# A change to a kernel

A Trainium2 kernel in raw Bass. Each change is traced through the code before it is run; then its result is given, and at the end why.

## The inputs

The reference program's inputs, by name, type and shape:

~~~text
x: float32 [4, 256, 512]
ctx_4096: float32 [4, 64, 512]
g_xattn: float32 [2]
g_ffn: float32 [2]
L0_xattn_Wq: float32 [512, 4096]
L0_xattn_bq: float32 [4096]
L0_xattn_Wkv: float32 [512, 2048]
L0_xattn_bkv: float32 [2048]
L0_xattn_Wo: float32 [4096, 512]
L0_xattn_bo: float32 [512]
L0_ffn_w_gate_up: float32 [2752, 512]
L0_ffn_w_down: float32 [512, 1376]
L1_xattn_Wq: float32 [512, 4096]
L1_xattn_Wk: float32 [512, 1024]
L1_xattn_Wv: float32 [512, 1024]
L1_xattn_Wo: float32 [4096, 512]
L1_xattn_q_norm_w: float32 [128]
L1_xattn_k_norm_w: float32 [128]
L1_ffn_base_W: float32 [512, 512]
L1_ffn_gate_W: float32 [28, 512]
L1_ffn_lora_A: float32 [28, 8, 512]
L1_ffn_lora_B: float32 [28, 512, 8]
~~~

## The kernel

This version passes the check below. Parts that the changes do not touch are left out, as marked.

~~~python
import concourse.bass as bass
from concourse import mybir
from contextlib import ExitStack
F32 = mybir.dt.float32
F32R = mybir.dt.float32r
ALU = mybir.AluOpType
ACT = mybir.ActivationFunctionType
AX = mybir.AxisListType
PART = 128
BATCH, SEQ, HID = 4, 256, 512
CTX = 64
CH = HID // PART
NT = BATCH * SEQ // PART
HD = 128
NKV = 8
GH = 4
INNER = 1376
IC = 11
# ... lines 19 to 24 left out
KVW = CH * 2 * HD
QW = GH * HID
def f(ap):
    return ap.bitcast(F32)
# ... lines 29 to 43 left out
class LayerNorm:
    def __init__(self, k, sem):
        self.k = k
        self.stats, self.mv, self.ms, self.rstd, self.xn, self.turned, self.hi_done, self.split = (
            sem("ln_" + n) for n in ("stats", "mv", "ms", "rstd", "xn", "turned", "hi", "split"))
    def dve_stats(self, dve, c, t):
        k, m = self.k, NT * c + t
        dve.bn_stats(k.ln_st[:, t, :], k.x[:, t, :]).then_inc(self.stats, 1)
        dve.wait_ge(self.stats, m + 1)
        dve.bn_aggr(k.ln_mv[:, t, :], k.ln_st[:, t, :]).then_inc(self.mv, 1)
    def pool_rstd(self, pool, c, t):
        k, m = self.k, NT * c + t
        pool.wait_ge(self.mv, m + 1)
        pool.tensor_scalar(k.ln_rs[:, t:t + 1], k.ln_mv[:, t, 1:2], LN_EPS, None, ALU.add).then_inc(self.ms, 1)
        pool.wait_ge(self.ms, m + 1)
        pool.tensor_tensor(k.ln_rs[:, t:t + 1], k.ln_rs[:, t:t + 1], k.minus_half[:, 0:1], ALU.pow).then_inc(self.rstd, 1)
    def dve_norm(self, dve, c, t):
        k, m = self.k, NT * c + t
        dve.wait_ge(self.rstd, m + 1)
        if m >= 2:
            dve.wait_ge(self.turned, m - 1)
        dve.tensor_scalar(k.xn_tok[:, t % 2, :], k.x[:, t, :], k.ln_mv[:, t, 0:1], k.ln_rs[:, t:t + 1],
                          ALU.subtract, ALU.mult).then_inc(self.xn, 1)
    def pe_turn(self, pe, c, t, bank):
        k, m = self.k, NT * c + t
        pe.wait_ge(self.xn, m + 1)
        if m >= 2:
            pe.wait_ge(self.split, m - 1)
        for i in range(CH):
            last = pe.transpose(bank[:, i * PART:(i + 1) * PART], k.xn_tok[:, t % 2, i * PART:(i + 1) * PART], k.ident[:, :])
        last.then_inc(self.turned, 1)
    def act_hi(self, act, c, t, bank):
        k, m = self.k, NT * c + t
        act.wait_ge(self.turned, m + 1)
        act.activation(k.xnT[0][:, :, t * PART:(t + 1) * PART], bank.rearrange("p (c q) -> p c q", c=CH),
                       ACT.Copy).then_inc(self.hi_done, 1)
    def dve_lo(self, dve, c, t, bank):
        k, m = self.k, NT * c + t
# ... lines 82 to 110 stand in the diff
        sem(n) for n in ("ident0", "ident", "gates", "gbo", "ctx_hi", "ctx_lo", "bo_added"))
    kv_in, q_in, o_in, kv_hi, q_hi, o_hi, kv_lo, q_lo, o_lo, bqr_hi, bqr_lo, bias_in, bqk_zero = (
        sem("a0_" + n) for n in ("kv_in", "q_in", "o_in", "kv_hi", "q_hi", "o_hi", "kv_lo", "q_lo", "o_lo",
                                 "bqr_hi", "bqr_lo", "bias_in", "bqk_zero"))
    prep_full, prep_hi, prep_free, s_full, s_max, nb_ready, p_exp, p_rec, p_ready, pt_full, pt_hi, pt_lo, o_full, x_done = (
        sem("a0_" + n) for n in ("prep_full", "prep_hi", "prep_free", "s_full", "s_max", "nb", "p_exp", "p_rec",
                                 "p_ready", "pt_full", "pt_hi", "pt_lo", "o_full", "x_done"))
# ... lines 118 to 129 left out
    s_bank, pt_bank, o_bank = [k.bank[3], k.bank[4]], k.bank[5], [k.bank[6], k.bank[7]]
    raw = {"kv": k.raw_kv, "q": k.raw_q, "o": k.raw_o}
    wts = {"kv": k.w_kv, "q": k.w_q, "o": k.w_o}
    width = {"kv": KVW, "q": QW, "o": QW}
# ... lines 134 to 144 left out
    def ln_bank(t):
        return k.bank[t % 2]
    def spread(stat):
        return stat.unsqueeze(2).to_broadcast([PART, GH, CTX])
    def sync(sp):
        sp.dma_start(k.xn_tok[:, :, :].rearrange("p a b -> p (a b)"), k.d["ctxT"]).then_inc(in_ctx, 16)
        for kind in ("kv", "q", "o"):
            sp.dma_start(raw[kind][:, :], k.d["w0" + kind][0:PART, :]).then_inc(arrived[kind], 16)
# ... lines 153 to 155 left out
        sp.dma_start(k.gate_raw[:, :], k.d["gates"].to_broadcast([PART, 4])).then_inc(in_small, 16)
        sp.dma_start(k.bo[:, :], k.d["bo"].to_broadcast([PART, HID])).then_inc(in_small, 16)
        sp.dma_start(k.normw[:, :], k.d["normw"]).then_inc(in_small, 16)
        with sp.Fori(1, NKV) as g:
            for kind in ("kv", "q", "o"):
                sp.wait_ge(lo_of[kind], g * CONV[kind])
                sp.dma_start(raw[kind][:, :], k.d["w0" + kind][bass.ts(g, PART), :]).then_inc(arrived[kind], 16)
    def gpsimd(pool):
        def lo_piece(kind, g, i):
# ... lines 165 to 168 left out
            pool.tensor_tensor(wts[kind][1][:, s], raw[kind][:, s], f(wts[kind][0][:, s]), ALU.subtract).then_inc(lo_of[kind], 1)
        def bq_rows(g):
            pool.wait_ge(bqr_hi, g + 1)
            pool.tensor_tensor(by_head(k.bq_rep[1][:, :]), k.bias[:, 0:GH].unsqueeze(2).to_broadcast([PART, GH, 32]),
                               by_head(f(k.bq_rep[0][:, :])), ALU.subtract).then_inc(bqr_lo, 1)
        def body(g, nxt):
# ... lines 175 to 199 left out
        for t in range(NT):
            pool.wait_ge(ln.xn, t + 1)
# ... lines 202 to 208 left out
    def vector(dve):
        def conv(kind, g):
# ... lines 211 to 213 left out
            dve.tensor_copy(wts[kind][0][:, :], raw[kind][:, 0:width[kind]]).then_inc(hi_of[kind], 1)
# ... lines 215 to 218 left out
        def own_lo(kind, pieces):
            dve.wait_ge(hi_of[kind], 1)
            dve.tensor_tensor(wts[kind][1][:, :], raw[kind][:, 0:width[kind]], f(wts[kind][0][:, :]),
                              ALU.subtract).then_inc(lo_of[kind], pieces)
        def prep(base, fill):
# ... lines 224 to 236 left out
            else:
                _, h, pr = fill
# ... lines 239 to 243 left out
        def x_add(g, t):
            dve.wait_ge(o_full, NT * g + t + 1)
            dve.scalar_tensor_tensor(out=k.x[:, t, :], in0=o_bank[t % 2], scalar=k.gate[:, 0:1],
                                     in1=k.x[:, t, :], op0=ALU.mult, op1=ALU.add).then_inc(x_done, 1)
        def body(g, nxt):
            base = HEAD + FILLS * g
            for s in range(NT + 3):
                n = NT * g + s
                if s >= 4:
                    x_add(g, s - 4)
                    if not nxt:
                        dve.wait_ge(x_done, n - 3)
# ... lines 256 to 267 left out
                if 2 <= s < NT + 2:
                    t = s - 2
                    dve.wait_ge(pt_hi, n - 1)
                    dve.tensor_tensor(k.pT0[1][:, t % 2, :], pt_bank[:, 0:256], f(k.pT0[0][:, t % 2, :]),
                                      ALU.subtract).then_inc(pt_lo, 1)
# ... lines 273 to 284 left out
        dve.tensor_tensor(k.ctxT[1][:, :], ctx_raw, f(k.ctxT[0][:, :]), ALU.subtract).then_inc(ctx_lo, 1)
# ... lines 286 to 315 left out
        dve.wait_ge(x_done, NT * NKV)
# ... lines 317 to 321 left out
    def scalar(act):
        def prep(base, fill):
# ... lines 324 to 335 left out
            else:
                _, h, pr = fill
# ... lines 338 to 341 left out
        def body(g, nxt):
# ... lines 343 to 377 left out
    def tensor(pe):
        def prep(base, fill, g):
# ... lines 380 to 400 left out
            else:
                _, h, pr = fill
# ... lines 403 to 407 left out
        def body(g, first, nxt):
            base = HEAD + FILLS * g
            for s in range(NT + 3):
# ... lines 411 to 434 left out
                if s >= 3:
# ... lines 436 to 441 left out
                    if not (first and t < 2):
                        pe.wait_ge(x_done, n - 4)
# ... lines 444 to 455 left out
        for t in range(NT):
            ln.pe_turn(pe, 0, t, o_bank[t % 2])
        pe.wait_ge(ln.split, NT)
        body(0, True, True)
        with pe.Fori(1, NKV - 1) as g:
            body(g, False, True)
        body(NKV - 1, False, False)
        for t in range(NT - 3, NT):
            ln.pe_turn(pe, 1, t, ln_bank(t))
    run(nc, sync, gpsimd, vector, scalar, tensor)
def ffn0_buffers(k, scope, sb, pair):
    k.raw_gu1 = sb(scope, "raw_gu1", [CH * 2 * PART])
    k.w_gu = [pair(scope, f"w_gu{n}", [CH * 2 * PART]) for n in range(2)]
# ... lines 469 to 475 stand in the diff
    dn_hi, dn_lo = sem("f0_dn_hi"), sem("f0_dn_lo")
    gu_full, tanh_done, a_done, h_done = sem("f0_gu_full"), sem("f0_tanh"), sem("f0_a"), sem("f0_h")
    h_hi, h_lo, o_full, x_done = sem("f0_h_hi"), sem("f0_h_lo"), sem("f0_o_full"), sem("f0_x_done")
    STEPS = [(half, i) for half in range(2) for i in range(IC)]
# ... lines 480 to 485 stand in the diff
        full = min(i1, IC - 1) - i0
        out = [(slice(0, PART), i0, full)]
        if i1 == IC:
            out.append((slice(0, ILAST), IC - 1, 1))
        return out
    with nc.Block() as block:
        @block.sync
        def _(sp):
            def gu(n):
                _, i = STEPS[n]
                w = CH * 2 * width(i)
# ... lines 497 to 514 stand in the diff
                w = CH * 2 * width(STEPS[n][1])
# ... lines 516 to 539 stand in the diff
                w = CH * 2 * width(STEPS[n][1])
                dve.wait_ge(gu_in[n % 2], 16 * (n // 2 + 1))
                if n >= 2:
                    dve.wait_ge(gu_full, n - 1)
                dve.tensor_copy(k.w_gu[n % 2][0][:, 0:w], raws[n % 2][:, 0:w]).then_inc(gu_whi, 1)
            def dn(j):
                raw, i0, i1 = DN[j]
                dve.wait_ge(dn_in[j], 16 * len(dn_slices(i0, i1)))
                for rows, i, n in dn_slices(i0, i1):
                    last = dve.tensor_copy(k.w_dn[0][rows, i:i + n, :],
                                           raw[rows, (i - i0) * HID:(i - i0 + n) * HID].rearrange("p (n c) -> p n c", n=n))
                last.then_inc(dn_hi, 1)
            w_hi(0)
            w_hi(1)
# ... lines 554 to 561 stand in the diff
                                         op0=ALU.add, op1=ALU.mult).then_inc(a_done, 1)
                dve.wait_ge(a_done, n + 1)
                if n >= 2:
# ... lines 565 to 577 stand in the diff
                half, i = STEPS[n]
                p = slice(0, width(i))
                act.wait_ge(h_done, n + 1)
                act.activation(k.hT[0][p, i, :], k.f_h[p, n % 2, :], ACT.Copy).then_inc(h_hi, 1)
            for n, (half, i) in enumerate(STEPS):
                p = slice(0, width(i))
# ... lines 584 to 589 stand in the diff
                w, s = width(i), n % 2
                pe.wait_ge(gu_wlo, n + 1)
                if n >= 2:
                    pe.wait_ge(h_done, n - 1)
                wg = [v[:, 0:CH * 2 * w].rearrange("p (c n) -> p c n", c=CH) for v in k.w_gu[s]]
                for j, bank in enumerate((gate_bank[s], up_bank[s])):
                    for c in range(CH):
# ... lines 597 to 608 stand in the diff
                                pe.wait_ge(h_lo, IC * half + m + 1)
# ... lines 610 to 615 stand in the diff
    k.kT = pair(scope, "kT1", [BATCH, SEQ + CTX])
    k.v = pair(scope, "v1", [BATCH, 3, HD])
    k.pT = pair(scope, "pT1", [3, GH, SEQ])
    k.oT = pair(scope, "oT1", [GH, SEQ])
    k.q_raw, k.k_raw = sb(scope, "q_raw", [2, GH * HD]), sb(scope, "k_raw", [3, HD])
    k.p1 = sb(scope, "p1", [2, GH, SEQ + CTX])
# ... lines 622 to 628 stand in the diff
        "q_in", "kv_in", "o_in", "q_whi", "kv_whi", "o_whi", "q_wlo", "kv_wlo", "o_wlo")
    kv_full, kv_hi, kv_split, cx_full, cx_hi, cx_split = sems("kv_full", "kv_hi", "kv_split", "cx_full", "cx_hi", "cx_split")
    q_full, q_copied, pv_full, pv_hi, pv_split, d_full, x_added = sems(
        "q_full", "q_copied", "pv_full", "pv_hi", "pv_split", "d_full", "x_added")
    t_full, t_hi, t_split, kt_full, kt_hi, kt_split, qt_full, qt_hi, qt_split = sems(
        "t_full", "t_hi", "t_split", "kt_full", "kt_hi", "kt_split", "qt_full", "qt_hi", "qt_split")
    ssk_ready, rk_ms, rk_ready, k_scaled, ssq_ready, rq_ms, rq_ready = sems(
        "ssk", "rk_ms", "rk", "k_scaled", "ssq", "rq_ms", "rq")
# ... lines 637 to 643 stand in the diff
    flat = {"kv": [w[:, :, :].rearrange("p a b -> p (a b)") for w in k.w_kv],
            "q": [w[:, :, :].rearrange("p a b -> p (a b)") for w in k.w_q],
            "o": [w[:, :, :].rearrange("p a b -> p (a b)") for w in k.w_o]}
    cols = {"kv": CH * 2 * HD, "q": CH * GH * HD, "o": GH * HID}
    raw = {"kv": k.raw_kv, "q": k.raw_q, "o": k.raw_o}
# ... lines 649 to 654 left out
        name = kind if kind in ("kv", "cx") else f"{kind}{j}"
        return by[(y_start(b) + order.index(name)) % 2]
# ... lines 657 to 662 stand in the diff
        tile, hp = PAIRS[j]
        return slice(tile * GH + 2 * hp, tile * GH + 2 * hp + 2)
    def loop(eng, body, tail):
        body(0, True, True)
        with eng.Fori(1, NKV - 1) as g:
            body(g, False, True)
        body(NKV - 1, False, False)
        tail(NKV * BATCH)
    with nc.Block() as block:
        @block.sync
        def _(sp):
            for kind, src in (("kv", "w1kv"), ("q", "w1q"), ("o", "w1o")):
                sp.dma_start(raw[kind][:, 0:cols[kind]], k.d[src][0:PART, :]).then_inc(arrived[kind], 16)
            with sp.Fori(1, NKV) as g:
                for kind, src in (("o", "w1o"), ("kv", "w1kv"), ("q", "w1q")):
                    sp.wait_ge(wlo[kind], g * CONV[kind])
                    sp.dma_start(raw[kind][:, 0:cols[kind]], k.d[src][bass.ts(g, PART), :]).then_inc(arrived[kind], 16)
        @block.gpsimd
        def _(pool):
            def w_lo(kind, g):
                n = cols[kind] // CONV[kind]
                pool.wait_ge(whi[kind], g + 1)
                for i in range(CONV[kind]):
                    s = slice(i * n, (i + 1) * n)
                    pool.tensor_tensor(flat[kind][1][:, s], raw[kind][:, s], f(flat[kind][0][:, s]),
                                       ALU.subtract).then_inc(wlo[kind], 1)
            def body(g, first, nxt):
                for b in range(BATCH):
                    n = BATCH * g + b
                    pool.wait_ge(ssk_ready, n + 1)
# ... lines 693 to 704 stand in the diff
            pool.memset(f(k.v[0][64:PART, :, 2, :]), 0.0)
            pool.memset(f(k.v[1][64:PART, :, 2, :]), 0.0)
            pool.memset(f(k.pT[0][64:PART, 2, :, :]), 0.0)
            pool.memset(f(k.pT[1][64:PART, 2, :, :]), 0.0).then_inc(pad_zero, 1)
            pool.wait_ge(pad_zero, 1)
            pool.memset(k.rms_eps[:, :], HD * RMS_EPS)
# ... lines 711 to 717 stand in the diff
                dve.wait_ge(arrived[kind], 16 * g + 16)
                dve.tensor_copy(flat[kind][0][:, :], raw[kind][:, 0:cols[kind]]).then_inc(whi[kind], 1)
            def t_lo(n, b, j):
                hp, kt = divmod(j, 3)
                p = slice(0, 64 if kt == 2 else PART)
                dve.wait_ge(t_hi, 6 * (n - 1) + j + 1)
                dve.tensor_tensor(k.pT[1][p, kt, 2 * hp:2 * hp + 2, :],
                                  x_bank(b, "t", j)[p, :].rearrange("p (h q) -> p h q", h=2),
                                  f(k.pT[0][p, kt, 2 * hp:2 * hp + 2, :]), ALU.subtract).then_inc(t_split, 1)
            def pv_lo(n, b, hp):
                dve.wait_ge(pv_hi, 2 * (n - 1) + hp + 1)
                dve.tensor_tensor(k.oT[1][:, 2 * hp:2 * hp + 2, :],
                                  y_bank(b, "pv", hp)[:, :].rearrange("p (h q) -> p h q", h=2),
                                  f(k.oT[0][:, 2 * hp:2 * hp + 2, :]), ALU.subtract).then_inc(pv_split, 1)
            def x_add(n, b, j):
                t = 2 * ((b - 1) % BATCH) + j
                dve.wait_ge(d_full, 2 * (n - 1) + j + 1)
                dve.scalar_tensor_tensor(out=k.x[:, t, :], in0=y_bank(b, "d", j)[:, :], scalar=k.gate[:, 1:2],
                                         in1=k.x[:, t, :], op0=ALU.mult, op1=ALU.add).then_inc(x_added, 1)
# ... lines 737 to 761 left out
            def body(g, first, nxt):
                for b in range(BATCH):
# ... lines 764 to 766 left out
                    dve.tensor_tensor(k.v[1][:, b, 0:2, :], bank[:, :, HD:2 * HD], f(k.v[0][:, b, 0:2, :]),
                                      ALU.subtract).then_inc(kv_split, 1)
                    if b % 2 == 0:
                        dve.wait_ge(cx_hi, 2 * g + b // 2 + 1)
                        for i in range(2):
                            last = dve.tensor_tensor(k.v[1][0:64, b + i, 2, :],
                                                     y_bank(b, "cx")[64 * i:64 * i + 64, HD:2 * HD],
                                                     f(k.v[0][0:64, b + i, 2, :]), ALU.subtract)
                        last.then_inc(cx_split, 1)
                    nk = 3 if b % 2 == 0 else 2
                    for i in range(nk):
# ... lines 778 to 783 stand in the diff
                    dve.wait_ge(rk_ready, n + 1)
                    for i in range(nk):
# ... lines 786 to 791 left out
                    q_squares(n, b, 1)
                    if prev:
# ... lines 794 to 799 stand in the diff
                                                    in1=f(k.kT[0][:, b, 0:SEQ]), op0=ALU.mult, op1=ALU.subtract)
                    if b % 2 == 0:
                        last = dve.scalar_tensor_tensor(
                            out=k.kT[1][:, b:b + 2, SEQ:KEYS], in0=bank[:, SEQ:SEQ + 128].rearrange("p (b k) -> p b k", b=2),
                            scalar=k.qkw[:, 0:1], in1=f(k.kT[0][:, b:b + 2, SEQ:KEYS]), op0=ALU.mult, op1=ALU.subtract)
                    last.then_inc(kt_split, 1)
                    for tile in range(2):
                        dve.wait_ge(qt_hi, 2 * n + tile + 1)
                        dve.tensor_tensor(k.qT[1][:, tile, :, :],
                                          x_bank(b, "q", tile)[:, :].rearrange("p (h q) -> p h q", h=GH),
                                          f(k.qT[0][:, tile, :, :]), ALU.subtract).then_inc(qt_split, 1)
                        if prev and tile == 0:
                            pv_lo(n, b, 1)
                    if b == BATCH - 1 and nxt:
                        w_hi("kv", g + 1)
                    row_max(n, 0)
                    row_max(n, 1)
# ... lines 817 to 822 stand in the diff
                    scale_p(n, 1)
                    if prev:
                        x_add(n, b, 1)
                    row_max(n, 3)
                    scale_p(n, 2)
                    scale_p(n, 3)
# ... lines 829 to 841 stand in the diff
            loop(dve, body, tail)
        @block.scalar
        def _(act):
            def t_evac(n, b, j):
                hp, kt = divmod(j, 3)
                p = slice(0, 64 if kt == 2 else PART)
# ... lines 848 to 854 left out
            def body(g, first, nxt):
                for b in range(BATCH):
# ... lines 857 to 892 left out
                    for j, (tile, hp) in enumerate(PAIRS):
                        act.wait_ge(nb_ready, 4 * n + j + 1)
                        for h in (2 * hp, 2 * hp + 1):
                            i = tile * GH + h
                            last = act.activation(k.p1[:, tile, h, :], s_pair(j)[:, h % 2, :], ACT.Exp,
# ... lines 898 to 908 stand in the diff
        def _(pe):
            def turn(n, b, j, alone=False):
# ... lines 911 to 917 stand in the diff
                elif j == 3 or alone and j == 2:
                    pe.wait_ge(t_split, 6 * (n - 1) + j - 1)
                rows = 64 if kt == 2 else PART
                for hh in range(2):
                    for tile in range(2):
                        last = pe.transpose(x_bank(b, "t", j)[0:rows, (2 * hh + tile) * PART:(2 * hh + tile + 1) * PART],
                                            k.p1[:, tile, 2 * hp + hh, kt * PART:kt * PART + rows], k.ident[:, :])
                last.then_inc(t_full, 1)
            def p_v(n, b, hp, alone=False):
                pb = (b - 1) % BATCH
# ... lines 928 to 940 left out
            def scores(n, b, j):
# ... lines 942 to 944 left out
                if hp == 0:
                    pe.wait_ge(qt_split, 2 * n + tile + 1)
# ... lines 947 to 952 left out
            def body(g, first, nxt):
                for b in range(BATCH):
# ... lines 955 to 958 left out
                    if deep:
                        pe.wait_ge(x_added, 2 * (n - 2) + 1)
# ... lines 961 to 967 left out
                    if deep:
                        pe.wait_ge(x_added, 2 * (n - 2) + 2)
# ... lines 970 to 1001 left out
                    for tile in range(2):
# ... lines 1003 to 1005 left out
                        elif prev:
# ... lines 1007 to 1011 left out
                        if prev and tile == 0:
# ... lines 1013 to 1018 stand in the diff
                        out(n, b, 0)
# ... lines 1020 to 1023 left out
            def tail(n):
                for j in range(6):
                    turn(n, 0, j, alone=True)
# ... lines 1027 to 1034 stand in the diff
    k.w_base, k.w_ag, k.w_b = pair(scope, "w_base", [CH, HID]), pair(scope, "w_ag", [CH, 256]), pair(scope, "w_b", [2, HID])
    k.ag = sb(scope, "ag", [2, 256])
# ... lines 1037 to 1042 left out
def ffn1_phase(nc, k, sem):
    def sems(*names):
        return [sem("f1_" + n) for n in names]
    w_in, b_in, ag_in, base_hi, ag_hi, b_hi, w_lo, pad = sems("w_in", "b_in", "ag_in", "base_hi", "ag_hi", "b_hi", "w_lo", "pad")
    ag_full, ag_out, o_full, t_full, t_hi, t_lo, x_done, stored = sems(
# ... lines 1048 to 1050 left out
    o_bank, ag_bank, t_bank = k.bank[0:3], k.bank[3:5], k.bank[5:7]
    with nc.Block() as block:
        @block.sync
        def _(sp):
            sp.dma_start(k.raw_kv[:, 0:CH * (LR + NEXP)], k.d["w_ag"]).then_inc(ag_in, 16)
            sp.dma_start(k.raw_q[:, :], k.d["w_base"]).then_inc(w_in, 16)
            sp.dma_start(k.raw_o[:, 0:HID], k.d["w_b"][0:PART, :]).then_inc(b_in, 16)
            sp.dma_start(k.raw_o[0:R1, HID:2 * HID], k.d["w_b"][PART:LR, :]).then_inc(b_in, 16)
            for t in range(NT):
                sp.wait_ge(x_done, t + 1)
                sp.dma_start(k.out[t * PART:(t + 1) * PART, :], k.x[:, t, :]).then_inc(stored, 16)
            sp.wait_ge(stored, 16 * NT)
# ... lines 1063 to 1065 left out
        def _(pool):
            pool.iota(k.iota_i[:, :], pattern=[[1, NEXP]], base=0, channel_multiplier=0).then_inc(iota_i, 1)
            for w in k.w_ag:
                last = pool.memset(f(w[:, :, LR + NEXP:256]), 0.0)
            last.then_inc(pad, 1)
            pool.wait_ge(ag_hi, 1)
            pool.tensor_tensor(k.w_ag[1][:, :, 0:LR + NEXP], raw_ag, f(k.w_ag[0][:, :, 0:LR + NEXP]),
                               ALU.subtract).then_inc(w_lo, 1)
            pool.wait_ge(base_hi, 1)
            pool.tensor_tensor(k.w_base[1][:, :, :], raw_base, f(k.w_base[0][:, :, :]), ALU.subtract).then_inc(w_lo, 1)
            pool.wait_ge(b_hi, 1)
            pool.tensor_tensor(k.w_b[1][:, 0, :], k.raw_o[:, 0:HID], f(k.w_b[0][:, 0, :]), ALU.subtract)
            pool.tensor_tensor(k.w_b[1][0:R1, 1, :], k.raw_o[0:R1, HID:2 * HID], f(k.w_b[0][0:R1, 1, :]),
                               ALU.subtract).then_inc(w_lo, 1)
        @block.vector
        def _(dve):
# ... lines 1082 to 1092 left out
            dve.tensor_copy(k.w_b[0][0:R1, 1, :], k.raw_o[0:R1, HID:2 * HID]).then_inc(b_hi, 1)
            dve.wait_ge(iota_i, 1)
            link(dve.tensor_copy(k.iota[:, :], k.iota_i[:, :]))
            for s in range(NT + 2):
# ... lines 1097 to 1120 left out
                if 1 <= s <= NT:
# ... lines 1122 to 1124 left out
                    dve.tensor_tensor(k.hgT[1][0:R1, u, 1, :], t_bank[u][0:R1, PART:2 * PART],
                                      f(k.hgT[0][0:R1, u, 1, :]), ALU.subtract).then_inc(t_lo, 1)
                if s >= 2:
                    t = s - 2
                    dve.wait_ge(o_full, t + 1)
                    dve.scalar_tensor_tensor(out=k.x[:, t, :], in0=o_bank[t % 3][:, :], scalar=k.gate[:, 3:4],
                                             in1=k.x[:, t, :], op0=ALU.mult, op1=ALU.add).then_inc(x_done, 1)
        @block.scalar
        def _(act):
            for s in range(NT + 1):
                if s < NT:
                    act.wait_ge(ag_full, s + 1)
                    if s >= 2:
                        act.wait_ge(hg_done, s - 1)
                    act.activation(k.ag[:, s % 2, :], ag_bank[s % 2][:, 0:256], ACT.Copy).then_inc(ag_out, 1)
                    act.wait_ge(t_gap, s + 1)
                    act.activation(k.eg[:, s % 2, :], k.gap[:, s % 2, :], ACT.Exp).then_inc(exp_done, 1)
                if s >= 1:
                    u = (s - 1) % 2
                    act.wait_ge(t_full, s)
                    act.activation(k.hgT[0][:, u, 0, :], t_bank[u][:, 0:PART], ACT.Copy)
                    act.activation(k.hgT[0][0:R1, u, 1, :], t_bank[u][0:R1, PART:2 * PART], ACT.Copy).then_inc(t_hi, 1)
        @block.tensor
        def _(pe):
            pe.wait_ge(pad, 1)
            for s in range(NT + 2):
                if s < NT:
                    tok = slice(s * PART, (s + 1) * PART)
                    if s == 0:
                        pe.wait_ge(w_lo, 1)
                    if s >= 2:
                        pe.wait_ge(ag_out, s - 1)
                    for c in range(CH):
                        last = mm3(pe, ag_bank[s % 2][:, 0:256], [w[:, c, tok] for w in k.xnT],
                                   [w[:, c, :] for w in k.w_ag], c == 0, c == CH - 1)
                    last.then_inc(ag_full, 1)
                    if s == 0:
                        pe.wait_ge(w_lo, 2)
                    if s >= 3:
                        pe.wait_ge(x_done, s - 2)
                    for c in range(CH):
                        mm3(pe, o_bank[s % 3][:, :], [w[:, c, tok] for w in k.xnT], [w[:, c, :] for w in k.w_base],
                            c == 0, False)
                if 1 <= s <= NT:
                    u = (s - 1) % 2
                    pe.wait_ge(hg_done, s)
                    if s >= 3:
                        pe.wait_ge(t_lo, s - 2)
                    pe.transpose(t_bank[u][:, 0:PART], k.hg[:, u, 0:PART], k.ident[:, :])
                    pe.transpose(t_bank[u][0:R1, PART:2 * PART], k.hg[:, u, PART:LR], k.ident[:, :]).then_inc(t_full, 1)
                if s >= 2:
                    t = s - 2
                    if s == 2:
                        pe.wait_ge(w_lo, 3)
                    pe.wait_ge(t_lo, t + 1)
                    mm3(pe, o_bank[t % 3][:, :], [w[:, t % 2, 0, :] for w in k.hgT], [w[:, 0, :] for w in k.w_b], False, False)
                    mm3(pe, o_bank[t % 3][:, :], [w[0:R1, t % 2, 1, :] for w in k.hgT],
                        [w[0:R1, 1, :] for w in k.w_b], False, True).then_inc(o_full, 1)
def build(nc, d, out, phases=("attn0", "ffn0", "attn1", "ffn1")):
    k = Kernel()
    k.d = d
    with ExitStack() as stack:
        def sem(name):
# ... lines 1188 to 1203 left out
        k.bank = [k.psum[:, n * 512:(n + 1) * 512] for n in range(8)]
# ... lines 1205 to 1207 left out
        ln = LayerNorm(k, sem)
        if "attn0" in phases:
            with ExitStack() as scope:
                k.bo, k.gbo = sb(scope, "bo", [HID]), sb(scope, "gbo", [HID])
# ... lines 1212 to 1214 left out
                k.bqk = sb(scope, "bqk", [BATCH, GH, CTX], F32R)
                k.kvT = pair(scope, "kvT0", [2, BATCH * CTX])
                k.WK = pair(scope, "WK", [CH, BATCH, GH, CTX])
                k.VW = pair(scope, "VW", [GH // 2, BATCH, HID])
                k.p0 = sb(scope, "p0", [4, GH * CTX])
                k.mx0, k.nb0, k.sum0 = (sb(scope, n, [2, GH]) for n in ("mx0", "nb0", "sum0"))
                k.rinv0 = sb(scope, "rinv0", [4, GH])
                k.pT0 = pair(scope, "pT0", [2, 2 * PART])
                attn0_phase(nc, k, sem, ln)
# ... lines 1224 to 1237 stand in the diff
                return
        done = sem("out_done")
        with nc.Block() as block:
            @block.sync
            def _(sp):
                sp.dma_start(out.rearrange("(t p) c -> p t c", p=PART), k.x[:, :, :]).then_inc(done, 16)
                sp.wait_ge(done, 16)
def layouts(inputs):
# ... lines 1246 to 1255 left out
    half = NKV * HD
    biases = np.concatenate([a["L0_xattn_bq"].reshape(NKV, GH, HD).transpose(0, 2, 1),
                             bkv.reshape(2, NKV, HD).transpose(1, 2, 0)], 2).reshape(NKV * HD, GH + 2)
    gu = a["L0_ffn_w_gate_up"]
# ... lines 1260 to 1297 left out
~~~

## The check

Each version is built for the chip and then run in the instruction-level simulator with its race detector on. The run must end, and the outputs must be finite and agree with the reference within bounds. A version can fail by a data race, a semaphore race, a deadlock, NaN or inf, wrong values, a read of memory that it has not written, or a refusal by the build. The simulator fills memory that was never written with NaN and refuses most reads of bytes that still belong to an earlier tile.

## Change 1, to the kernel above

~~~diff
--- before.py
+++ after.py
@@ -82,29 +82,6 @@
         dve.wait_ge(self.hi_done, m + 1)
         dve.tensor_tensor(k.xnT[1][:, :, t * PART:(t + 1) * PART], bank.rearrange("p (c q) -> p c q", c=CH),
                           f(k.xnT[0][:, :, t * PART:(t + 1) * PART]), ALU.subtract).then_inc(self.split, 1)
-def ln_phase(nc, k, ln, c):
-    with nc.Block() as block:
-        @block.vector
-        def _(dve):
-            for t in range(NT):
-                ln.dve_stats(dve, c, t)
-            for t in range(NT):
-                ln.dve_norm(dve, c, t)
-                if t >= 1:
-                    ln.dve_lo(dve, c, t - 1, k.bank[(t - 1) % 4])
-            ln.dve_lo(dve, c, NT - 1, k.bank[(NT - 1) % 4])
-        @block.gpsimd
-        def _(pool):
-            for t in range(NT):
-                ln.pool_rstd(pool, c, t)
-        @block.tensor
-        def _(pe):
-            for t in range(NT):
-                ln.pe_turn(pe, c, t, k.bank[t % 4])
-        @block.scalar
-        def _(act):
-            for t in range(NT):
-                ln.act_hi(act, c, t, k.bank[t % 4])
 def attn0_phase(nc, k, sem, ln):
     in_ctx, in_x, in_small = sem("in_ctx"), [sem(f"in_x{t}") for t in range(4)], sem("in_small")
     ident0, ident, gates, gbo_done, ctx_hi, ctx_lo, bo_added = (
@@ -469,7 +446,7 @@
     k.w_dn = pair(scope, "w_dn", [IC, HID])
     k.hT = pair(scope, "hT", [IC, 512])
     k.f_tanh, k.f_a, k.f_h = (sb(scope, n, [2, 512]) for n in ("f_tanh", "f_a", "f_h"))
-def ffn0_phase(nc, k, sem):
+def ffn0_phase(nc, k, sem, ln):
     gu_in = [sem(f"f0_gu_in{n}") for n in range(2)]
     gu_whi, gu_wlo = sem("f0_gu_whi"), sem("f0_gu_wlo")
     dn_in = [sem(f"f0_dn_in{n}") for n in range(3)]
@@ -480,6 +457,8 @@
     raws = [k.raw_kv, k.raw_gu1]
     DN = [(k.raw_q, 0, 4), (k.raw_o, 4, 8), (k.raw_q, 8, 11)]
     gate_bank, up_bank, o_bank = [k.bank[0], k.bank[2]], [k.bank[1], k.bank[3]], k.bank[4:8]
+    def ln_bank(j):
+        return k.bank[j]
     def width(i):
         return ILAST if i == IC - 1 else PART
     def dn_slices(i0, i1):
@@ -497,18 +476,22 @@
                 if n >= 2:
                     sp.wait_ge(gu_wlo, n - 1)
                 sp.dma_start(raws[n % 2][:, 0:w], k.d["w_gu"][:, i * 1024:i * 1024 + w]).then_inc(gu_in[n % 2], 16)
-            gu(0)
-            gu(1)
-            for j, (raw, i0, i1) in enumerate(DN):
+            def dn(j):
+                raw, i0, i1 = DN[j]
                 if j == 2:
-                    sp.wait_ge(dn_lo, 1)
+                    sp.wait_ge(dn_lo, 4)
                 for rows, i, n in dn_slices(i0, i1):
                     src = k.d["w_down"][i * PART:i * PART + rows.stop * n, :].rearrange("(n p) c -> p n c", n=n)
                     dst = raw[rows, (i - i0) * HID:(i - i0 + n) * HID].rearrange("p (n c) -> p n c", n=n)
                     sp.dma_start(dst, src).then_inc(dn_in[j], 16)
-                gu(2 + j)
-            for n in range(5, len(STEPS)):
+            gu(0)
+            gu(1)
+            dn(0)
+            dn(1)
+            for n in range(2, len(STEPS)):
                 gu(n)
+                if n == 6:
+                    dn(2)
         @block.gpsimd
         def _(pool):
             def w_lo(n):
@@ -516,24 +499,28 @@
                 pool.wait_ge(gu_whi, n + 1)
                 pool.tensor_tensor(k.w_gu[n % 2][1][:, 0:w], raws[n % 2][:, 0:w], f(k.w_gu[n % 2][0][:, 0:w]),
                                    ALU.subtract).then_inc(gu_wlo, 1)
-            def dn(j):
-                raw, i0, i1 = DN[j]
+            def dn(i):
+                j, p = i // 4, slice(0, width(i))
+                raw, i0, _ = DN[j]
                 pool.wait_ge(dn_hi, j + 1)
-                for rows, i, n in dn_slices(i0, i1):
-                    last = pool.tensor_tensor(k.w_dn[1][rows, i:i + n, :],
-                                              raw[rows, (i - i0) * HID:(i - i0 + n) * HID].rearrange("p (n c) -> p n c", n=n),
-                                              f(k.w_dn[0][rows, i:i + n, :]), ALU.subtract)
-                last.then_inc(dn_lo, 1)
+                pool.tensor_tensor(k.w_dn[1][p, i, :], raw[p, (i - i0) * HID:(i - i0 + 1) * HID],
+                                   f(k.w_dn[0][p, i, :]), ALU.subtract).then_inc(dn_lo, 1)
             w_lo(0)
             w_lo(1)
             for n, (half, i) in enumerate(STEPS):
                 if n + 2 < len(STEPS):
                     w_lo(n + 2)
-                if n in (1, 3, 5):
-                    dn(n // 2)
+                if n < IC - 1:
+                    dn(n)
+                if n == IC - 2:
+                    dn(IC - 1)
                 p = slice(0, width(i))
                 pool.wait_ge(h_hi, n + 1)
                 pool.tensor_tensor(k.hT[1][p, i, :], k.f_h[p, n % 2, :], f(k.hT[0][p, i, :]), ALU.subtract).then_inc(h_lo, 1)
+                if IC + 1 <= n < IC + 5:
+                    ln.pool_rstd(pool, 2, n - IC - 1)
+            for t in range(4, NT):
+                ln.pool_rstd(pool, 2, t)
         @block.vector
         def _(dve):
             def w_hi(n):
@@ -554,8 +541,8 @@
             for n, (half, i) in enumerate(STEPS):
                 if n + 2 < len(STEPS):
                     w_hi(n + 2)
-                if n in (1, 3, 5):
-                    dn(n // 2)
+                if n in (0, 2, 6):
+                    dn({0: 0, 2: 1, 6: 2}[n])
                 p, s = slice(0, width(i)), n % 2
                 dve.wait_ge(tanh_done, n + 1)
                 dve.scalar_tensor_tensor(out=k.f_a[p, s, :], in0=k.f_tanh[p, s, :], scalar=1.0, in1=gate_bank[s][p, :],
@@ -565,13 +552,25 @@
                     dve.wait_ge(h_lo, n - 1)
                 dve.scalar_tensor_tensor(out=k.f_h[p, s, :], in0=k.f_a[p, s, :], scalar=0.5, in1=up_bank[s][p, :],
                                          op0=ALU.mult, op1=ALU.mult).then_inc(h_done, 1)
+                if IC + 1 <= n < IC + 5:
+                    ln.dve_stats(dve, 2, n - IC - 1)
+                if IC + 2 <= n < IC + 6:
+                    ln.dve_norm(dve, 2, n - IC - 2)
+                if IC + 3 <= n < IC + 7:
+                    ln.dve_lo(dve, 2, n - IC - 3, o_bank[n - IC - 3])
                 if i == IC - 1:
                     for j in range(4):
                         dve.wait_ge(o_full, 4 * half + j + 1)
                         t = 4 * half + j
                         dve.scalar_tensor_tensor(out=k.x[:, t, :], in0=o_bank[j][:, :], scalar=k.gate[:, 2:3],
                                                  in1=k.x[:, t, :], op0=ALU.mult, op1=ALU.add).then_inc(x_done, 1)
-            dve.wait_ge(x_done, 8)
+                        dve.wait_ge(x_done, t + 1)
+                        if half == 1:
+                            ln.dve_stats(dve, 2, t)
+                            ln.dve_norm(dve, 2, t)
+                            if j >= 1:
+                                ln.dve_lo(dve, 2, t - 1, ln_bank(j - 1))
+            ln.dve_lo(dve, 2, NT - 1, ln_bank(3))
         @block.scalar
         def _(act):
             def hi(n):
@@ -584,6 +583,10 @@
                 act.wait_ge(gu_full, n + 1)
                 act.activation(k.f_tanh[p, n % 2, :], gate_bank[n % 2][p, :], ACT.Tanh, scale=0.5).then_inc(tanh_done, 1)
                 hi(n)
+                if IC + 3 <= n < IC + 7:
+                    ln.act_hi(act, 2, n - IC - 3, o_bank[n - IC - 3])
+            for j in range(4):
+                ln.act_hi(act, 2, 4 + j, ln_bank(j))
         @block.tensor
         def _(pe):
             for n, (half, i) in enumerate(STEPS):
@@ -597,12 +600,14 @@
                         last = mm3(pe, bank[0:w, :], [v[:, c, j * w:(j + 1) * w] for v in wg],
                                    [v[:, c, half * 512:(half + 1) * 512] for v in k.xnT], c == 0, c == CH - 1)
                 last.then_inc(gu_full, 1)
+                if IC + 3 <= n < IC + 7:
+                    ln.pe_turn(pe, 2, n - IC - 3, o_bank[n - IC - 3])
                 if i == IC - 1:
                     if half == 0:
-                        pe.wait_ge(dn_lo, len(DN))
+                        pe.wait_ge(dn_lo, IC)
                     for j in range(4):
                         if half == 1:
-                            pe.wait_ge(x_done, j + 1)
+                            pe.wait_ge(ln.split, 2 * NT + j + 1)
                         for m in range(IC):
                             p = slice(0, width(m))
                             if j == 0:
@@ -610,6 +615,11 @@
                             last = mm3(pe, o_bank[j][:, :], [v[p, m, j * PART:(j + 1) * PART] for v in k.hT],
                                        [v[p, m, :] for v in k.w_dn], m == 0, m == IC - 1)
                         last.then_inc(o_full, 1)
+                        if half == 1 and j >= 1:
+                            if j == 1:
+                                pe.wait_ge(h_done, len(STEPS))
+                            ln.pe_turn(pe, 2, 3 + j, ln_bank(j - 1))
+            ln.pe_turn(pe, 2, NT - 1, ln_bank(3))
 def attn1_buffers(k, scope, sb, pair):
     k.w_q, k.w_kv, k.w_o = pair(scope, "w1q", [CH, GH * HD]), pair(scope, "w1kv", [CH, 2 * HD]), pair(scope, "w1o", [GH, HID])
     k.qT = pair(scope, "qT1", [2, GH, PART])
@@ -622,7 +632,7 @@
     k.dump, k.rms_eps = sb(scope, "dump", [2 * GH + 3, HD]), sb(scope, "rms_eps", [2 * GH])
     k.ssk, k.rk = sb(scope, "ssk", [3]), sb(scope, "rk", [3])
     k.ssq, k.rq, k.mx, k.nb, k.rs, k.rinv = (sb(scope, n, [2 * GH]) for n in ("ssq", "rq", "mx", "nb", "rs", "rinv"))
-def attn1_phase(nc, k, sem):
+def attn1_phase(nc, k, sem, ln):
     def sems(*names):
         return [sem("a1_" + n) for n in names]
     q_in, kv_in, o_in, q_whi, kv_whi, o_whi, q_wlo, kv_wlo, o_wlo = sems(
@@ -637,7 +647,7 @@
     s_full, mx_ready, nb_ready, exp_done, rinv_ready, p_scaled, pad_zero = sems(
         "s_full", "mx", "nb", "exp", "rinv", "p_scaled", "pad_zero")
     CONV = {"kv": 2, "q": 4, "o": 4}
-    KEYS = SEQ + CTX
+    KEYS, UNITS = SEQ + CTX, NKV * BATCH
     bx, by = k.bank[4:6], k.bank[6:8]
     PAIRS = [(0, 0), (0, 1), (1, 0), (1, 1)]
     ctx4 = [w[:, :].rearrange("p (c n) -> p c n", c=CH) for w in k.ctxT]
@@ -657,6 +667,8 @@
     def x_bank(b, kind, j=0):
         at = {"t": j, "k": 6, "q": 7 + j}[kind]
         return bx[(9 * b + at) % 2]
+    def ln_bank(b, i):
+        return bx[(9 * b + 1 + i) % 2] if b < BATCH else bx[i]
     def s_pair(j):
         return k.psum[:, (j % 2) * 1024:(j % 2) * 1024 + 1024].rearrange("p (h n) -> p h n", h=2)[:, :, 0:KEYS]
     def stat(j):
@@ -693,12 +705,15 @@
                     pool.tensor_tensor(k.rk[:, :], k.ssk[:, :], k.rms_eps[:, 0:3], ALU.add).then_inc(rk_ms, 1)
                     pool.wait_ge(rk_ms, n + 1)
                     pool.tensor_tensor(k.rk[:, :], k.rk[:, :], k.minus_half[:, 0:3], ALU.pow).then_inc(rk_ready, 1)
+                    if not nxt and b >= 2:
+                        ln.pool_rstd(pool, 3, 2 * b - 4)
+                        ln.pool_rstd(pool, 3, 2 * b - 3)
+                    if b == 1:
+                        w_lo("o", g)
                     pool.wait_ge(ssq_ready, n + 1)
                     pool.tensor_tensor(k.rq[:, :], k.ssq[:, :], k.rms_eps[:, :], ALU.add).then_inc(rq_ms, 1)
                     pool.wait_ge(rq_ms, n + 1)
                     pool.tensor_tensor(k.rq[:, :], k.rq[:, :], k.minus_half[:, 0:8], ALU.pow).then_inc(rq_ready, 1)
-                    if b == 0:
-                        w_lo("o", g)
                     if b == BATCH - 1 and nxt:
                         w_lo("kv", g + 1)
                         w_lo("q", g + 1)
@@ -711,7 +726,7 @@
             pool.memset(k.ssk[:, :], 1.0).then_inc(pad_zero, 1)
             w_lo("kv", 0)
             w_lo("q", 0)
-            loop(pool, body, lambda n: None)
+            loop(pool, body, lambda n: [ln.pool_rstd(pool, 3, t) for t in range(4, NT)])
         @block.vector
         def _(dve):
             def w_hi(kind, g):
@@ -778,6 +793,9 @@
                         last = dve.tensor_tensor_reduce(k.dump[:, 2 * GH + i, :], k.k_raw[:, i, :], k.k_raw[:, i, :], 1.0, 0.0,
                                                         ALU.mult, ALU.add, k.ssk[:, i:i + 1])
                     last.then_inc(ssk_ready, 1)
+                    if not nxt and b >= 2:
+                        ln.dve_stats(dve, 3, 2 * b - 4)
+                        ln.dve_stats(dve, 3, 2 * b - 3)
                     if prev:
                         t_lo(n, b, 0)
                         t_lo(n, b, 1)
@@ -794,6 +812,9 @@
                         t_lo(n, b, 4)
                         t_lo(n, b, 5)
                         pv_lo(n, b, 0)
+                    if not nxt and b >= 2:
+                        ln.dve_norm(dve, 3, 2 * b - 4)
+                        ln.dve_norm(dve, 3, 2 * b - 3)
                     dve.wait_ge(kt_hi, n + 1)
                     bank = x_bank(b, "k")
                     last = dve.scalar_tensor_tensor(out=k.kT[1][:, b, 0:SEQ], in0=bank[:, 0:SEQ], scalar=k.qkw[:, 0:1],
@@ -817,6 +838,9 @@
                     scale_p(n, 0)
                     if prev:
                         x_add(n, b, 0)
+                    if not nxt and b >= 2:
+                        ln.dve_lo(dve, 3, 2 * b - 4, ln_bank(b, 0))
+                        ln.dve_lo(dve, 3, 2 * b - 3, ln_bank(b, 1))
                     row_max(n, 2)
                     if b == BATCH - 1 and nxt:
                         w_hi("q", g + 1)
@@ -829,13 +853,24 @@
                     if b == 0:
                         w_hi("o", g)
             def tail(n):
+                ln.dve_stats(dve, 3, 4)
+                ln.dve_stats(dve, 3, 5)
                 for j in range(6):
                     t_lo(n, 0, j)
+                ln.dve_norm(dve, 3, 4)
+                ln.dve_norm(dve, 3, 5)
                 for hp in range(2):
                     pv_lo(n, 0, hp)
+                for i in range(2):
+                    ln.dve_lo(dve, 3, 4 + i, ln_bank(4, i))
                 for j in range(2):
                     x_add(n, 0, j)
-                dve.wait_ge(x_added, 2 * n)
+                    dve.wait_ge(x_added, 2 * (n - 1) + j + 1)
+                    ln.dve_stats(dve, 3, 6 + j)
+                for j in range(2):
+                    ln.dve_norm(dve, 3, 6 + j)
+                for j in range(2):
+                    ln.dve_lo(dve, 3, 6 + j, ln_bank(4, j))
             dve.wait_ge(pad_zero, 2)
             w_hi("kv", 0)
             w_hi("q", 0)
@@ -898,11 +933,16 @@
                                                   bias=k.nb[:, i:i + 1], scale=k.rq[:, i:i + 1],
                                                   accum_out=k.rs[:, i:i + 1])
                         last.then_inc(exp_done, 1)
+                        if j == 1 and not nxt and b >= 2:
+                            ln.act_hi(act, 3, 2 * b - 4, ln_bank(b, 0))
+                            ln.act_hi(act, 3, 2 * b - 3, ln_bank(b, 1))
             def tail(n):
                 for j in range(6):
                     t_evac(n, 0, j)
                 for hp in range(2):
                     pv_evac(n, 0, hp)
+                for t in range(4, NT):
+                    ln.act_hi(act, 3, t, ln_bank(4, t % 2))
             act.wait_ge(pad_zero, 2)
             loop(act, body, tail)
         @block.tensor
@@ -911,7 +951,9 @@
                 hp, kt = divmod(j, 3)
                 if kt == 0:
                     pe.wait_ge(p_scaled, 4 * (n - 1) + 3 + hp)
-                if j < 2:
+                if isinstance(n, int) and n >= UNITS - 1 and j < 2:
+                    pe.wait_ge(ln.split, NT * 3 + 2 * (n - UNITS + 1) + j + 1)
+                elif j < 2:
                     pe.wait_ge(qt_split, 2 * n - 1 + j)
                 elif j == 4:
                     pe.wait_ge(t_split, 6 * (n - 1) + 4)
@@ -1013,6 +1055,10 @@
                             p_v(n, b, 1)
                     scores(n, b, 0)
                     scores(n, b, 1)
+                    if not nxt and b >= 2:
+                        pe.wait_ge(qt_split, 2 * n + 2)
+                        ln.pe_turn(pe, 3, 2 * b - 4, ln_bank(b, 0))
+                        ln.pe_turn(pe, 3, 2 * b - 3, ln_bank(b, 1))
                     if prev:
                         if b == 1:
                             pe.wait_ge(o_wlo, CONV["o"] * (g + 1))
@@ -1027,8 +1073,12 @@
                 pe.wait_ge(x_added, 2 * (n - 1))
                 for hp in range(2):
                     p_v(n, 0, hp, alone=True)
+                for i in range(2):
+                    ln.pe_turn(pe, 3, 4 + i, ln_bank(4, i))
                 for j in range(2):
                     out(n, 0, j)
+                for i in range(2):
+                    ln.pe_turn(pe, 3, 6 + i, ln_bank(4, i))
             pe.wait_ge(pad_zero, 2)
             loop(pe, body, tail)
 def ffn1_buffers(k, scope, sb, pair):
@@ -1224,14 +1274,12 @@
         if "ffn0" in phases:
             with ExitStack() as scope:
                 ffn0_buffers(k, scope, sb, pair)
-                ffn0_phase(nc, k, sem)
+                ffn0_phase(nc, k, sem, ln)
         if "attn1" in phases:
-            ln_phase(nc, k, ln, 2)
             with ExitStack() as scope:
                 attn1_buffers(k, scope, sb, pair)
-                attn1_phase(nc, k, sem)
+                attn1_phase(nc, k, sem, ln)
         if "ffn1" in phases:
-            ln_phase(nc, k, ln, 3)
             with ExitStack() as scope:
                 ffn1_buffers(k, scope, sb, pair)
                 ffn1_phase(nc, k, sem)
~~~

### Trace

1. The diff, in order.
- `ln_phase` is removed (it used banks 0 to 3 and every ln semaphore).
- ffn0 gets `ln` and `ln_bank(j)` = banks 0 to 3.
- ffn0 sync: `dn(0)`, `dn(1)` come after `gu(1)`, `dn(2)` after `gu(6)`, with wait `dn_lo` 4.
- ffn0 pool: one lo piece per i, so `dn_lo` reaches 11; `pool_rstd` at n=12..15 and after the loop.
- ffn0 vector: `dn` at n=0, 2, 6; stats at n=12..15, norm at 13..16, lo at 14..17; tiles 4..7 in the last step.
- ffn0 scalar and tensor: `act_hi` and `pe_turn` at n=14..17 on banks 4..7, then tiles 4..7 on banks 0..3; `x_done` wait replaced by `split`.
- attn1: `UNITS`=32, `ln_bank(b,i)` on banks 4/5, LN c=3 in the last g for b=2, 3 and in the tail; `w_lo("o")` moves to b=1; new `ln.split` wait in `turn`.
- build: the two `ln_phase` calls go.

2. ffn0 down-weight loads. Does `dn(2)` overwrite raw_q too early? DN[0] and DN[2] share raw_q. Pool runs `dn(0)..dn(3)` in order at n=0..3, one increment each, and `dn(0)` waited `dn_hi` 1, so `sp.wait_ge(dn_lo, 4)` covers both readers of raw_q. Pieces: i=10 gives j=2, p=0:96 (1376-1280), columns 1024:1536, which is what the second DMA slice writes. `dn_in[2]` gets two DMAs and the wait is 32. Pool issues ten pieces at n=0..9 plus `dn(10)` at n=9, which is 11 = IC.

3. Can sync and DVE block each other around n=6? DVE n=6 first runs `w_hi(8)`, which needs `gu(8)`, issued after `dn(2)`. `dn(2)` needs `dn_lo` 4 from pool n=3. `gu(8)` needs `gu_wlo` 7, `w_lo(6)` at pool n=4, which needs `w_hi(6)` at DVE n=4. Nothing there waits for DVE n=6. At n=0, `dn(0)` on DVE follows `w_hi(2)` and pool's `dn(0)` follows `w_lo(2)`; the `gu_full` 1 that `w_hi(2)` needs comes from preloaded steps.

4. LN tiles 0..3 in ffn0, c=2, m=16..19. x[0..3] is finished at DVE n=10, and the added `dve.wait_ge(x_done, t + 1)` stands between write and read. n=12: stats(0), `mv` 17; pool n=12 raises `rstd` 17. n=13: norm(0), `xn` 17. n=14: PE does gu(14), then turn(0), which waits `xn` 17 and `split` 15. ACT `hi(14)` needs `h_done` 15, which DVE gives before its lo(0). DVE norm(1) precedes lo(0), and lo(0) waits `hi_done` 17. PE n=15 needs `h_done` 14 and `xn` 18, both already reached. Norm(2) at n=15 waits `turned` 17 from PE n=14. n=17: turn(3), hi(3), lo(3) repeat the pattern. No cycle.

5. Who else uses those bytes? Banks 4..7 were last read by the half-0 x add, before norm on DVE. `act_hi` overwrites xnT tokens 0..511, while half 1 reads 512..1023; the half-0 matmuls precede the turn on PE, and the Trainium skill's tensor engine page says matmuls complete in program order, so `turned` covers them.

6. The removed `pe.wait_ge(x_done, j + 1)`: its replacement `split` 17+j comes from lo(j), which reads o_bank[j] on DVE after that bank's x add and the `x_done` waits. This is stronger than before.

7. Last step, n=21. Banks 0..3 were gate and up for n=20 and n=21. `pe.wait_ge(h_done, len(STEPS))` at j=1 precedes turn(4) into bank 0, and h_done 22 follows tanh and both DVE reads. DVE j=0: x add, stats(4), norm(4), needing `rstd` 21 from pool after its loop. PE j=1 gives `o_full` 6, then turn(4) on `xn` 21. DVE j=1 ends in lo(4), needing `hi_done` 21. Then j=2: `o_full` 7, turn(5); j=3: turn(6), `split` 21 reached; turn(7) in bank 3 last, `split` 22. Norm(6) waits `turned` 21, norm(7) 22: each is issued before PE needs anything later from DVE. xnT tokens 512..1023 have no reader left.

8. attn1: which x tiles are final? `x_add(n,b,j)` writes tile 2((b-1)%4)+j. In g=7, b=1 finishes tiles 0, 1, b=2 finishes 2, 3, b=3 finishes 4, 5, and the tail 6, 7. LN takes 0, 1 at b=2, 2, 3 at b=3, 4, 5 at the tail start. The tiles match.

9. Is the DVE write of x ordered with `dve_stats` on the same engine? The Trainium skill's vector page says the drain does not make a same-engine read after write safe. At b=3, `stats(3)` reads what `x_add(n,2,1)` wrote. After that add come `row_max(n,3)`, then `scale_p(n,2)` and `scale_p(n,3)`. ACT's exp j=3 waits `nb_ready` 4n+4, which must follow row_max 3, itself behind the add on DVE's strict FIFO. The body of `scale_p` is left out; to scale exponentials by their sums it has to follow that exp. PE's printed `x_added` waits 2(n-2)+1 and +2 in each deep unit give a second chain, at least for j=0. The tail waits `2 * (n - 1) + j + 1` explicitly for tiles 6, 7.

10. Banks in the body. q0 uses bx[(9b+7)%2], q1 bx[(9b+8)%2]; `ln_bank` i=0 and 1 have the same parities. `pe.wait_ge(qt_split, 2 * n + 2)` frees both. The next t0, t1 are at 9(b+1), with the same parities as ln 0, 1. `turn` waits 24+2(n-31)+j+1: n=31 gives 25, 26 (tiles 0, 1); n=32 gives 27, 28 (tiles 2, 3). At n=30 the old branch is right, since no LN came before. In the Fori n is no int, and those units never reach 31.

11. Order within b=2 (n=30). DVE: ssk, stats, waits for rk, norm, kt, qt, row_max 0 and 1, scale_p 0, x_add 0, lo, row_max 2. Pool: rk, rstd, rq. PE: scores 0, 1, qt wait, LN turns on `xn` 25, 26, then `out`. ACT: exp 0, 1, act_hi, exp 2. x_add 0 needs `out` behind the turns, which need only norm; act_hi needs only turned; exp 2 waits for row_max 2 behind lo, whose `hi_done` ACT has already given. No cycle. Norm(2) at b=3 waits `turned` 25, reached at b=2.

12. Tail. PE turn(4) into bx[0] waits `xn` 29; norm(4) follows all six `t_lo` on DVE, so t4 and t5 have been read. Turns 6, 7 wait `split` 29, 30, the lo of tiles 4, 5 in those banks. ACT's `t % 2` matches `4 + i` and `6 + i`. DVE lo(4), (5) come before x_add, and PE's turns 4, 5 before `out`; pv_lo needs `p_v`, which precedes both. Pool's lambda gives rstd 4..7.

13. xnT in attn1: overwritten tiles belong to batch b-2 or earlier in the last g, and PE's turn follows its projections in order.

14. Moved `w_lo("o")`: `w_hi("o", g)` is at the end of b=0, PE waits `o_wlo` only at b=1 after scores. Pool at b=1 does it before rq, with no input from b=1's later work. Sync's load of o for g+1 waits 4(g+1), still ahead of its use.

15. Removing the blocks also removes their closing waits; xnT is now finished inside the ffn0 and attn1 Blocks, whose end separates them from the readers. The ln buffers are the ones `ln_phase` used between scopes, so they outlive the scopes. No new operand kinds or allocations appear.

16. No fault is found. The riskiest accesses are the LN transposes into banks 4/5 in attn1, closed by `qt_split, 2 * n + 2` and the `ln.split` wait in `turn`; the same-engine x read at b=3 rests partly on unprinted lines. The forecast is a pass.

Verdict before the run: it passes the check (chance of passing: 88 in 100).

### Result

The version passed the check.

## Why change 1 passed

A near version deadlocked:

~~~text
DeadlockException: Deadlock detected!
simulate(): machine quiescent with 29 timeline(s) still parked — deadlock:
  core 0 I-2535: parked on SemWait { wait: SyncWait { sync_type: semaphore, id: 156, ant_name: Some("f0_dn_lo"), wait_mode: sem_ge_imm, wait_value: Some(4), wait_reg: None }, receive_overhead_ns: 0 }
  core 0 I-2592: parked on SemWait { wait: SyncWait { sync_type: semaphore, id: 150, ant_name: Some("f0_gu_whi"), wait_mode: sem_ge_imm, wait_value: Some(5), wait_reg: None }, receive_overhead_ns: 35 }
[cut]
~~~

From that version to this one:

~~~diff
--- before.py
+++ after.py
@@ -477,7 +477,6 @@
                     sp.wait_ge(gu_wlo, n - 1)
                 sp.dma_start(raws[n % 2][:, 0:w], k.d["w_gu"][:, i * 1024:i * 1024 + w]).then_inc(gu_in[n % 2], 16)
-            gu(0)
-            gu(1)
-            for j, (raw, i0, i1) in enumerate(DN):
+            def dn(j):
+                raw, i0, i1 = DN[j]
                 if j == 2:
                     sp.wait_ge(dn_lo, 4)
@@ -486,7 +485,12 @@
                     dst = raw[rows, (i - i0) * HID:(i - i0 + n) * HID].rearrange("p (n c) -> p n c", n=n)
                     sp.dma_start(dst, src).then_inc(dn_in[j], 16)
-                gu(2 + j)
-            for n in range(5, len(STEPS)):
+            gu(0)
+            gu(1)
+            dn(0)
+            dn(1)
+            for n in range(2, len(STEPS)):
                 gu(n)
+                if n == 6:
+                    dn(2)
         @block.gpsimd
         def _(pool):
~~~

The most fragile place is the sync queue in ffn0. `dn(2)` reloads raw_q and stands behind `sp.wait_ge(dn_lo, 4)`, and everything after it on that queue is held.

Pool gives `dn_lo` 4 at n=3, after `w_lo(4)` at n=2 and `w_lo(5)` at n=3. Those need the raw data of `gu(4)` and `gu(5)`.

The near version issued `gu(2 + j)` after each down load, so only `gu(0)` to `gu(3)` preceded the wait. Pool had run `dn(0)` and `dn(1)`, so `dn_lo` stood at 2. It then parked in `w_lo(4)` on `gu_whi` 5, which needs `w_hi(4)` and so `gu(4)`, queued behind `dn(2)`. The message shows these two parked waits: `f0_dn_lo` 4 and `f0_gu_whi` 5.

Here `if n == 6: dn(2)` places `gu(2)` to `gu(6)` ahead of the wait. `gu(6)` needs `gu_wlo` 5, which is `w_lo(4)`. Pool can then reach n=3 with nothing from behind the wait. DVE at n=6 needs `gu(8)`, which needs `gu_wlo` 7 from pool n=4, also reachable.

The deciding rule comes from the code: an in-order queue must not hold a load behind a wait whose increment depends on that load. The message confirms it.

The trace in hindsight. The forecast was right. Steps 2 and 3 decided it: `dn_lo` 4 comes from pool n=3, and "Nothing there waits for DVE n=6" holds on recount. Step 3 did not name `gu(4)` and `gu(5)` as the loads that must precede `sp.wait_ge(dn_lo, 4)`, though its chain through `w_lo(6)` and `gu(8)` lies beyond them. Step 9 rested on left-out lines for the body of `scale_p`; the pass settles that doubt for the simulator's check, not for a chip.

To carry over. When a count that a load queue waits for is split into finer increments inside another engine's loop, list the loads that engine needs to reach the awaited value and check that all of them are issued before the wait.
